# A change to a kernel

A Trainium2 kernel in raw Bass. Each change is traced through the code before it is run; then its result is given, and at the end why.

## The inputs

The reference program's inputs, by name, type and shape:

~~~text
L0_attn_x: float32 [16, 512, 128]
L0_attn_ln1_g: float32 [128]
L0_attn_ln1_b: float32 [128]
L0_attn_WQ: float32 [128, 128]
L0_attn_bQ: float32 [128]
L0_attn_WK: float32 [128, 128]
L0_attn_bK: float32 [128]
L0_attn_WV: float32 [128, 128]
L0_attn_bV: float32 [128]
L0_attn_WO: float32 [128, 128]
L0_attn_bO: float32 [128]
L0_attn_Wg: float32 [128, 128]
L0_attn_bg: float32 [128]
L0_attn_A: float32 [64]
L0_attn_Bw: float32 [128, 64]
L0_attn_Cw: float32 [64, 128]
L0_attn_ln2_g: float32 [128]
L0_attn_ln2_b: float32 [128]
L0_attn_W1: float32 [128, 512]
L0_attn_b1: float32 [512]
L0_attn_W2: float32 [512, 128]
L0_attn_b2: float32 [128]
L0_ffn_norm_weight: float32 [128]
L0_ffn_gate_weight: bfloat16 [8, 128]
L0_ffn_gate_bias: bfloat16 [8]
L0_ffn_mlp1_weight: bfloat16 [8, 256, 128]
L0_ffn_mlp1_bias: bfloat16 [8, 256]
L0_ffn_mlp2_weight: bfloat16 [8, 128, 128]
L0_ffn_mlp2_bias: bfloat16 [8, 128]
~~~

## The kernel

This version passes the check below. Parts that the changes do not touch are left out, as marked.

~~~python
from contextlib import ExitStack
import numpy as np
import concourse.bass as bass
from concourse import mybir
ALU = mybir.AluOpType
ACT = mybir.ActivationFunctionType
AX = mybir.AxisListType
F32 = mybir.dt.float32
BF16 = mybir.dt.bfloat16
B, T, D = 16, 512, 128
P = 128
NT = T // P
H, DH = 16, 8
NPAIR = H // 2
HG = 4
NG = H // HG
NCH = NG * NT
N = 64
DFF = 512
NJ = DFF // P
E, I = 8, 128
VW = 32
NPART = 3
SHIFT = 6 * DH
# ... lines 25 to 28 left out
NEG = -1e30
TIE = -1e-37
CONSTS = 4
class Signal:
    def __init__(self, sem, per):
        self.sem, self.per = sem, per
def build(nc, a, out):
    with ExitStack() as ctx:
        def sb(name, shape, dt=F32):
            return ctx.enter_context(nc.sbuf_tensor(name, shape, dt))
        def signal(name, per):
            return Signal(ctx.enter_context(nc.semaphore(name)), per)
        ps = ctx.enter_context(nc.psum_tensor("ps", [P, 8, 512], F32))
        def bank(k):
            return ps[:, k, :]
        def bank_t(k):
            return ps[:, k, :].rearrange("p (t d) -> p t d", t=NT)
# ... lines 46 to 49 left out
        ident = sb("ident", [P, P])
        identb = sb("identb", [P, P], BF16)
        mask = sb("mask", [P, 2, 2 * P], BF16)
        sel = sb("sel", [P, E, P], BF16)
        tie = sb("tie", [P, E, E])
        half = sb("half", [P, NT])
        zrow = sb("zrow", [NPART, T], BF16)
        wq, wk, wv, wo, wg = (sb(n, [P, P]) for n in ("wq", "wk", "wv", "wo", "wg"))
        bw = sb("bw", [P, P])
        cw = sb("cw", [P, P])
        ncw = sb("ncw", [P, P])
        w1 = sb("w1", [P, DFF])
        w2 = sb("w2", [P, NJ, P])
        cols = {n: sb(n, [P, 1]) for n in ("ln1_g", "ln1_b", "bQ", "bK", "ln2_g", "ln2_b")}
        b1c = sb("b1c", [P, NJ])
        acol = sb("acol", [P, 1])
        rows = {n: sb("row_" + n, [P, P]) for n in ("bV", "bg", "b2", "nw")}
        gbias_b = sb("gbias_b", [P, E], BF16)
        gbias = sb("gbias", [P, E])
# ... lines 69 to 71 left out
        mb_b = sb("mb_b", [P, E, 2], BF16)
        mbias = sb("mbias", [P, E, 2])
        b2st = sb("b2st", [P, P], BF16)
        xl = sb("xl", [P, 2, NT, D])
        stats = sb("stats", [P, NT, 6])
        mv = sb("mv", [P, NT, 2])
        r1, r1t, vv, r2, sq, sqm, rs = (sb(n, [P, NT]) for n in ("r1", "r1t", "vv", "r2", "sq", "sqm", "rs"))
        vt = sb("vt", [P, NT])
        xn = sb("xn", [P, 2, NT, D])
        xc = sb("xc", [P, 2, NT, D], BF16)
        junk = sb("junk", [P, NT, D], BF16)
        h0 = sb("h0", [P, NT, D])
        nf = sb("nf", [P, NT, D], BF16)
        hT = sb("hT", [P, T])
        nfT = sb("nfT", [P, 2, T], BF16)
        nfn = sb("nfn", [P, T], BF16)
        qp = sb("qp", [P, NPART, T], BF16)
        kp = sb("kp", [P, NPART, T], BF16)
        qr = sb("qr", [P, T])
        kr = sb("kr", [P, T])
        qz = [sb(f"qz{i}", [P, NPAIR, 2, T], BF16) for i in range(2)]
        kd = [sb(f"kd{i}", [P, NPAIR, T], BF16) for i in range(2)]
        va = sb("va", [P, 2, NT, H, VW])
        st = sb("st", [P, 2, T])
# ... lines 96 to 100 left out
        nmT = sb("nmT", [NPART * H, T], BF16)
# ... lines 102 to 121 left out
        cp = sb("cp", [P, NT, P], BF16)
# ... lines 123 to 134 left out
        h2T = sb("h2T", [P, T])
        hid = sb("hid", [P, NJ, T])
        sres = sb("sres", [P, NT, D])
        ga = sb("ga", [P, 2, T])
        warm = sb("warm", [P, NT])
        lin = sb("lin", [P, 2, T])
        gc = sb("gc", [P, 2, T])
        act_t = sb("act_t", [P, 3, T])
        cb = sb("cb", [P, NT, D], BF16)
        z = sb("z", [P, NT, D], BF16)
# ... lines 145 to 152 stand in the diff
        consts = signal("consts", 1)
        x_in = signal("x_in", 16)
        xr_in = signal("xr_in", 16)
        xn_copied = signal("xn_copied", 16)
        xc_copied = signal("xc_copied", 16)
        stacks_in = signal("stacks_in", 16 * 6)
        qk_out = signal("qk_out", 16 * 6)
        nm_out = signal("nm_out", 16)
        shift_in = signal("shift_in", 16 * 2)
        out_st = signal("out_st", 16)
        stats_ok = signal("stats_ok", 2)
        mv_ok = signal("mv_ok", 1)
        r1_step = signal("r1_step", 2)
        r2_step = signal("r2_step", 4)
        xn_ok = signal("xn_ok", 2)
        xc_ok = signal("xc_ok", 1)
        sq_ok = signal("sq_ok", 2)
        rs_step = signal("rs_step", 2)
        h0_ok = signal("h0_ok", NT)
        nf_ok = signal("nf_ok", 2)
        hT_ps = signal("hT_ps", 1)
        hT_ok = signal("hT_ok", 1)
        q_ps = signal("q_ps", 1)
        k_ps = signal("k_ps", 1)
        v_ps = signal("v_ps", 1)
        u_ps = signal("u_ps", 1)
        g_ps = signal("g_ps", 1)
        qkhi_ok = signal("qkhi_ok", 2)
        qkr_ok = signal("qkr_ok", 2)
        qkmid_ok = signal("qkmid_ok", 2)
        qklo_ok = signal("qklo_ok", 2)
        v_ok = signal("v_ok", 1)
        st_ok = signal("st_ok", 1)
# ... lines 186 to 191 left out
        nmT_ok = signal("nmT_ok", 1)
        sT_ps = signal("sT_ps", NCH)
        exp_ok = signal("exp_ok", NCH)
        pt_ok = signal("pt_ok", NCH)
        pv_ps = signal("pv_ps", NCH)
# ... lines 197 to 203 left out
        cw_ps = signal("cw_ps", 1)
# ... lines 205 to 241 left out
        def apart(eng, b):
            if not isinstance(b, int):
                eng.sem_inc(spare[eng], 1)
        def set_spare(eng, name):
            spare[eng] = ctx.enter_context(nc.semaphore(name))
# ... lines 247 to 253 stand in the diff
        def row_of(v):
            return v.rearrange("(o d) -> o d", o=1).broadcast_to([P, v.shape[0]])
        def col_of(v, n=1):
            return v.rearrange("(j p) -> p j", j=n)
        WEIGHTS = [
            (wq[:], a["WQ"]), (wk[:], a["WK"]), (wv[:], a["WV"]), (wo[:], a["WO"]), (wg[:], a["Wg"]),
            (w1[:], a["W1"]), (w2[:], a["W2"].rearrange("(j p) d -> p j d", j=NJ)),
            *((cols[n][:], col_of(a[n])) for n in cols),
            (b1c[:], col_of(a["b1"], NJ)), (acol[0:N, :], col_of(a["A"])),
# ... lines 263 to 271 stand in the diff
            (ncw[N:N + 1, :], a["bO"].rearrange("(o d) -> o d", o=1)),
# ... lines 273 to 286 stand in the diff
            return tensor[b] if isinstance(b, int) else tensor[bass.ds(b, 1)].rearrange("o p t d -> (o p) t d")
        block = ctx.enter_context(nc.Block())
        def schedule(eng, body):
# ... lines 290 to 293 left out
                body(2 * pair + 1, 1)
            for b in range(B - 2, B + 1):
                body(b, b % 2)
# ... lines 297 to 315 stand in the diff
                    sp.wait_ge(*done(ob_ok, b - 1))
# ... lines 317 to 326 stand in the diff
                        sp.wait_ge(*done(qklo_ok, b + 2, n + 1))
                        for first, count in ((0, 3), (3, 2), (5, 1)):
# ... lines 329 to 340 stand in the diff
                        first = 64 * par
                        sp.dma_start(qz[q][first + SHIFT:first + SHIFT + NPART, :, par],
                                     zrow[:].unsqueeze(1).to_broadcast([NPART, NPAIR, T])).then_inc(stacks_in.sem, 16)
# ... lines 344 to 349 stand in the diff
                    sp.dma_start(xnr[:], xn[:, 1 - q]).then_inc(xn_copied.sem, 16)
                    sp.wait_ge(*done(xc_ok, b + 1))
                    sp.wait_ge(*done(z_ok, b))
                    sp.dma_start(xcr[:], xc[:, 1 - q]).then_inc(xc_copied.sem, 16)
            schedule(sp, body)
# ... lines 355 to 363 stand in the diff
                        src = m1raw[:, 2 * k + c // 2, c % 2, :]
                    else:
                        src = m2raw[:, 4 * (k - 4) + c, :]
                    mm = nc.tensor.transpose(bank_bf(k)[:, P * c:P * (c + 1)], src, identb[:])
                mm.then_inc(expert_ps.sem, 1)
            all_set(pe)
            def score_t(b, q, n):
                g, j = n // NT, n % NT
                if n == 0:
                    pe.wait_ge(*done(stacks_in, b))
                    pe.wait_ge(*done(shift_in, b))
# ... lines 375 to 382 left out
                for pr in range(2):
                    p = 2 * g + pr
                    o = bank(2 * (n % 2) + pr).rearrange("p (r q) -> p r q", r=2)[:, :, 0:w_q]
                    mm = nc.tensor.matmul(o, kd[q][:, p, P * j:P * (j + 1)], qz[q][:, p, :, P * j:P * j + w_q],
# ... lines 387 to 405 left out
            def values(b, q, n):
# ... lines 407 to 416 left out
                for c in range(HG):
                    mm = nc.tensor.matmul(ps[32 * c:32 * (c + 1), 6, P * j:P * j + w_q], va[:, q, j, HG * g + c, :],
# ... lines 419 to 421 left out
            def turn_out(b, g):
# ... lines 423 to 427 left out
                for t in range(NT):
                    mm = nc.tensor.transpose(bank_t(7)[:, t], ot[:, P * t:P * (t + 1)], ident[:])
                mm.then_inc(ott_ps.sem, 1)
            def turn4(k, src):
                for t in range(NT):
                    mm = nc.tensor.transpose(k[:, P * t:P * (t + 1)], src(t), identb[:] if src(t).dtype == BF16 else ident[:])
# ... lines 434 to 439 stand in the diff
                    if main and n < NCH:
                        score_t(b, q, n)
                    if nxt and n < NCH:
                        score(b + 1, 1 - q, n, 1)
                    if main and 3 <= n < NCH + 3:
# ... lines 445 to 469 stand in the diff
                    for t in range(NT):
                        mm = nc.tensor.transpose(bank_bf(5)[0:NPART * H, P * t:P * (t + 1)], nm[:, t].rearrange("p r h -> p (r h)"), identb[:])
                    mm.then_inc(nm_ps.sem, 1)
                    pe.wait_ge(*done(route, b + 1))
                    turn4(bank_bf2(5), lambda t: cp[:, t]).then_inc(cT_ps.sem, 1)
                if nx2:
                    if not main:
                        pe.wait_ge(*done(gpre_ok, b + 1))
                    for t in range(NT):
                        mm = nc.tensor.matmul(bank_t(4)[:, t], hT[:, P * t:P * (t + 1)], wg[:], start=True, stop=True)
                    mm.then_inc(g_ps.sem, 1)
                if main:
# ... lines 482 to 487 left out
                    for t in range(NT):
                        mm = nc.tensor.matmul(bank_t(6)[:, t], st[:, q, P * t:P * (t + 1)], ncw[:], start=t == 0, stop=False,
# ... lines 490 to 527 left out
                if main:
# ... lines 529 to 531 left out
                    for t in range(NT):
                        mm = nc.tensor.matmul(bank_t(6)[:, t], aoT[:, P * t:P * (t + 1)], wo[:], start=False, stop=True,
# ... lines 534 to 559 left out
                    for t in range(NT):
                        for j in range(NJ):
                            if t == 0:
                                pe.wait_ge(*done(hid_ok, b, j + 1))
                            mm = nc.tensor.matmul(bank_t(6)[:, t], hid[:, j, P * t:P * (t + 1)], w2[:, j], start=j == 0, stop=j == NJ - 1)
                    mm.then_inc(w2_ps.sem, 1)
                elif nx2:
                    pe.wait_ge(*done(nf_ok, b + 2))
                    pe.wait_ge(*done(lg_ok, b + 1))
                    router()
                    logits()
            set_spare(pe, "pe_waited")
# ... lines 572 to 577 stand in the diff
                    m2[:, 4 * (k - 4):4 * (k - 3)].rearrange("p e d -> p (e d)")
                nc.scalar.activation(dst, bank_bf(k), ACT.Copy).then_inc(expert_sb.sem, 1)
            all_set(act)
            def body(b, q):
                main, nxt, nx2 = has(b), has(b + 1), has(b + 2)
                if has(b - 1):
                    act.wait_ge(*done(z_ok, b - 1))
                    act.wait_ge(*done(w_ok, b - 2))
                    nc.scalar.activation(zth[:], z[:], ACT.Tanh, scale=0.5).then_inc(zth_ok.sem, 1)
                if nxt:
# ... lines 588 to 593 stand in the diff
                    if main and n < NCH:
                        act.wait_ge(*done(sT_ps, b, n + 1))
                        if n >= NPT:
                            act.wait_ge(*done(pv_ps, b, n - NPT + 1))
                        else:
                            act.wait_ge(*done(pv_ps, b - 1, NCH - NPT + n + 1))
                        w_q = 2 * P if n % NT < NT - 1 else P
                        src = ps[:, 2 * (n % 2):2 * (n % 2) + 2, :].rearrange("p c (r q) -> p (c r) q", r=2)[:, :, 0:w_q]
                        nc.scalar.activation(pt[:, n % NPT, :, 0:w_q], src, ACT.Exp, scale=SCALE).then_inc(exp_ok.sem, 1)
                    if main and n >= 6 and (n - 6) % NT == 0:
                        g = (n - 6) // NT
# ... lines 605 to 633 stand in the diff
                    act.wait_ge(*done(shift_in, b))
                    nc.scalar.activation(nmT[:], bank_bf(5)[0:NPART * H, :], ACT.Copy).then_inc(nmT_ok.sem, 1)
                    act.wait_ge(*done(down_ps, b - 1))
                    nc.scalar.activation(cT[:, 1 - q], bank_bf2(5), ACT.Copy).then_inc(cT_ok.sem, 1)
                def router_in():
# ... lines 639 to 641 left out
                    nc.scalar.activation(nfn[:], bank_bf(6), ACT.Copy).then_inc(nfn_ok.sem, 1)
                if main:
# ... lines 644 to 646 left out
                    for e in range(E):
# ... lines 648 to 660 left out
                        if e == 6:
                            act.wait_ge(*done(h2T_ps, b))
                            act.wait_ge(*done(w1_ps, b - 1))
                            nc.scalar.activation(h2T[:], bank(6), ACT.Identity, bias=cols["ln2_b"][:], scale=cols["ln2_g"][:]).then_inc(h2T_ok.sem, 1)
                    for j, k in enumerate((6, 0, 1, 2)):
# ... lines 666 to 668 left out
                        nc.scalar.activation(hid[:, j], bank(k), ACT.Gelu, bias=b1c[:, j:j + 1]).then_inc(hid_ok.sem, 1)
                    act.wait_ge(*done(down_ps, b))
                    act.wait_ge(*done(z_ok, b - 1))
                    nc.scalar.activation(cb[:], bank_t(7), ACT.Copy).then_inc(cb_ok.sem, 1)
                elif nx2:
                    router_in()
# ... lines 675 to 692 stand in the diff
                    nc.vector.scalar_tensor_tensor(out=zth[:], in0=zth[:], scalar=1.0, in1=z[:], op0=ALU.add, op1=ALU.mult).then_inc(y_ok.sem, 1)
                else:
                    dve.wait_ge(*done(y_ok, b))
                    dve.wait_ge(*done(s_ok, b))
                    nc.vector.scalar_tensor_tensor(out=sres[:], in0=zth[:], scalar=0.5, in1=sres[:], op0=ALU.mult, op1=ALU.mult).then_inc(w_ok.sem, 1)
            def norm_stats(b, q, tiles):
                if tiles[0] == 0:
                    dve.wait_ge(*done(x_in, b))
                    dve.wait_ge(*done(mv_ok, b - 1))
                for t in tiles:
                    bn = nc.vector.bn_stats(stats[:, t], xl[:, q, t])
                bn.then_inc(stats_ok.sem, 1)
            def norm_moments(b):
                dve.wait_ge(*done(stats_ok, b))
                dve.wait_ge(*done(xn_ok, b - 1))
                apart(dve, b)
                for t in range(NT):
                    bn = nc.vector.bn_aggr(mv[:, t], stats[:, t])
                bn.then_inc(mv_ok.sem, 1)
            def norm_x(b, q, tiles):
                if tiles[0] == 0:
                    dve.wait_ge(*done(r1_step, b))
                    dve.wait_ge(*done(xn_copied, b - 2))
                for t in tiles:
                    ts = nc.vector.tensor_scalar(xn[:, q, t], xl[:, q, t], mv[:, t, 0:1], r1[:, t:t + 1], ALU.subtract, ALU.mult)
                ts.then_inc(xn_ok.sem, 1)
            def squares(b, q, tiles):
                if tiles[0] == 0:
                    dve.wait_ge(*done(xc_ok, b))
                    dve.wait_ge(*done(rs_step, b - 1))
                for t in tiles:
                    tr = nc.vector.tensor_tensor_reduce(junk[:, t], xc[:, q, t], xc[:, q, t], 1.0, 0.0, ALU.mult, ALU.add, sq[:, t:t + 1])
                tr.then_inc(sq_ok.sem, 1)
            def norm_f(b, q, tiles):
                if tiles[0] == 0:
                    dve.wait_ge(*done(rs_step, b))
                    dve.wait_ge(*done(nfT_ps, b - 1))
                for t in tiles:
                    ts = nc.vector.scalar_tensor_tensor(out=nf[:, t], in0=xc[:, q, t], scalar=rs[:, t:t + 1], in1=rows["nw"][:],
                                                        op0=ALU.mult, op1=ALU.mult)
                ts.then_inc(nf_ok.sem, 1)
            def route_rank(b):
                dve.wait_ge(*done(lg_ok, b))
                shape = [P, NT, E, E]
# ... lines 737 to 744 left out
            def route_mix(b, part):
# ... lines 746 to 751 left out
                elif part == 1:
# ... lines 753 to 755 left out
                    nc.vector.tensor_tensor(cmb[:], exs[:], zr[:].unsqueeze(2).to_broadcast([P, NT, E]), ALU.mult).then_inc(route.sem, 1)
                elif part == 2:
                    dve.wait_ge(*done(route, b, 9))
                    dve.wait_ge(*done(cT_ps, b - 1))
                    nc.vector.tensor_copy(cp[:, :, 0:E], cmb[:]).then_inc(route.sem, 1)
                    dve.wait_ge(*done(route, b, 10))
                    nc.vector.tensor_tensor(cr[:], cmb[:], cp[:, :, 0:E], ALU.subtract).then_inc(route.sem, 1)
                else:
                    dve.wait_ge(*done(route, b, 11))
# ... lines 765 to 770 stand in the diff
                    dve.wait_ge(*done(lg_ps, b + 2))
# ... lines 772 to 777 stand in the diff
                        step = 2 * n + pr
                        if nxt and n < NCH:
# ... lines 780 to 783 left out
                            src = bank(4 + pr).rearrange("p (r k) -> p r k", r=2)[:, :, lo:]
                            h = HG * g + 2 * pr
# ... lines 786 to 792 stand in the diff
                                norm_moments(b + 2)
                            if step in (12, 13):
                                norm_x(b + 2, q, (0, 1) if step == 12 else (2, 3))
                            if step in (18, 19):
                                squares(b + 2, q, (0, 1) if step == 18 else (2, 3))
                            if step in (26, 28):
                                norm_f(b + 2, q, (0, 1) if step == 26 else (2, 3))
                        if nxt and 8 <= step < 12:
                            route_mix(b + 1, step - 8)
                    if nxt and n == NCH:
# ... lines 803 to 810 left out
                        nc.vector.tensor_tensor(nm[:, :, 2], mr[:], nm[:, :, 1], ALU.subtract).then_inc(nm_step.sem, 1)
                    if main and n >= 8 and (n - 8) % NT == 0:
# ... lines 813 to 816 left out
                        o = bank_t(7).rearrange("p t (h v) -> p t h v", v=VW)
                        dve.wait_ge(*done(ao_ok, b, g))
                        nc.vector.reciprocal(rz[:], o[:, :, :, DH]).then_inc(rz_ok.sem, 1)
# ... lines 820 to 843 stand in the diff
                    nc.vector.tensor_tensor(s1[:], bank_t(5), xnr[:], ALU.add).then_inc(s1_ok.sem, 1)
                    def clip(e):
                        dve.wait_ge(*done(lin_ok, b, e + 1))
                        nc.vector.tensor_scalar(lin[:, e % 2], lin[:, e % 2], 1.0 - LIMIT, 1.0 + LIMIT, ALU.max, ALU.min).then_inc(clip_ok.sem, 1)
                    for e in range(E):
# ... lines 849 to 884 left out
                        if nx2 and e == 4:
                            logits_in()
                elif nx2:
                    logits_in()
# ... lines 889 to 894 stand in the diff
                    dve.wait_ge(*done(xc_copied, b))
                    nc.vector.tensor_tensor(z[:], xcr[:], cb[:], ALU.add).then_inc(z_ok.sem, 1)
                if main:
# ... lines 898 to 900 left out
                    nc.vector.tensor_tensor(sres[:], bank_t(6), x1b[:], ALU.add).then_inc(s_ok.sem, 1)
            set_spare(dve, "dve_waited")
            schedule(dve, body)
# ... lines 904 to 921 stand in the diff
                apart(pool, b)
                nc.gpsimd.tensor_scalar(tmp, src, scale, EPS, ALU.mult, ALU.add).then_inc(step.sem, 1)
                pool.wait_ge(*done(step, b, first + 1))
                nc.gpsimd.tensor_tensor(dst, tmp, half[:], ALU.pow).then_inc(step.sem, 1)
            def body(b, q):
                main, nxt, nx2 = has(b), has(b + 1), has(b + 2)
                for n in range(NCH + 1):
                    if main and n < NCH:
                        s = n % NPT
                        pool.wait_ge(*done(exp_ok, b, n + 1))
                        apart(pool, b)
                        sel1 = nc.gpsimd.affine_select(out=pt[:, s, :, 0:P], in_=pt[:, s, :, 0:P], compare_op=ALU.is_ge, fill=0.0, base=0,
                                                       pattern=[[0, HG], [1, P]], channel_multiplier=-1)
                        if n % NT < NT - 1:
                            sel1 = nc.gpsimd.affine_select(out=pt[:, s, :, P:], in_=pt[:, s, :, P:], compare_op=ALU.is_ge, fill=0.0, base=-1,
                                                           pattern=[[0, HG], [-1, P]], channel_multiplier=1)
                        sel1.then_inc(pt_ok.sem, 1)
                    if n == 1 and has(b - 1):
# ... lines 940 to 942 left out
                        nc.gpsimd.tensor_tensor(ob[:], sres[:], xr[:], ALU.add).then_inc(ob_ok.sem, 1)
                    if nx2 and n == 4:
                        pool.wait_ge(*done(mv_ok, b + 2))
                        inv_root(r1[:], r1t[:], mv[:, :, 1], 1.0, r1_step, b + 2, 0, ((xn_ok, b + 1, None),))
                    if nx2 and n == 6:
                        pool.wait_ge(*done(r1_step, b + 2))
                        nc.gpsimd.tensor_tensor(vv[:], mv[:, :, 1], r1[:], ALU.mult).then_inc(r2_step.sem, 1)
                        pool.wait_ge(*done(r2_step, b + 2, 1))
# ... lines 951 to 956 stand in the diff
                if nx2:
                    for n, (parts, rest) in enumerate(((qp, qr), (kp, kr))):
                        pool.wait_ge(*done(qkr_ok, b + 2, n + 1))
                        apart(pool, b)
                        nc.gpsimd.tensor_scalar(parts[:, 1], rest[:], 1.0, 0.0, ALU.mult, ALU.add).then_inc(qkmid_ok.sem, 1)
                        pool.wait_ge(*done(qkmid_ok, b + 2, n + 1))
                        nc.gpsimd.tensor_tensor(parts[:, 2], rest[:], parts[:, 1], ALU.subtract).then_inc(qklo_ok.sem, 1)
                if main:
# ... lines 965 to 998 left out
~~~

## The check

Each version is built for the chip and then run in the instruction-level simulator with its race detector on. The run must end, and the outputs must be finite and agree with the reference within bounds. A version can fail by a data race, a semaphore race, a deadlock, NaN or inf, wrong values, a read of memory that it has not written, or a refusal by the build. The simulator fills memory that was never written with NaN and refuses most reads of bytes that still belong to an earlier tile.

## Change 1, to the kernel above

~~~diff
--- before.py
+++ after.py
@@ -145,8 +145,11 @@
         zth = sb("zth", [P, NT, D])
         ob = sb("ob", [P, NT, D])
         blank_set = signal("blank_set", 1)
-        pool_set = signal("pool_set", 1)
+        copies_set = signal("copies_set", 1)
+        ident_set = signal("ident_set", 1)
+        masks_set = signal("masks_set", 1)
         weights_in = signal("weights_in", 1)
+        experts_in = signal("experts_in", 1)
         pad_in = signal("pad_in", 1)
         expert_ps = signal("expert_ps", 1)
         expert_sb = signal("expert_sb", 1)
@@ -247,7 +250,7 @@
         def done(signal, batch, count=None):
             value = batch * signal.per + (signal.per if count is None else count)
             if isinstance(value, int) and value <= 0:
-                return consts.sem, CONSTS
+                return blank_set.sem, 1
             return signal.sem, value
         x_d = a["x"].rearrange("b (t p) d -> b p t d", p=P)
         o_d = out.rearrange("b (t p) d -> b p t d", p=P)
@@ -263,9 +266,11 @@
             (rows["bV"][:], row_of(a["bV"])), (rows["bg"][:], row_of(a["bg"])),
             (rows["b2"][:], row_of(a["b2"])), (rows["nw"][:], row_of(a["norm_weight"])),
             (gbias_b[:], row_of(a["gate_bias"])), (gw[:], a["gate_weight"].rearrange("e h -> h e")),
+            (mb_b[:], a["mlp1_bias"].rearrange("e (i s) -> i e s", s=2)),
+        ]
+        EXPERTS = [
             (m1raw[:], a["mlp1_weight"].rearrange("e (i s) h -> i e s h", s=2)),
             (m2raw[:], a["mlp2_weight"].rearrange("e h i -> h e i")),
-            (mb_b[:], a["mlp1_bias"].rearrange("e (i s) -> i e s", s=2)),
         ]
         PADDED = [
             (bw[:, 0:N], a["Bw"]), (cw[0:N, :], a["Cw"]),
@@ -273,14 +278,17 @@
             *((b2st[E * c:E * (c + 1), :], a["mlp2_bias"]) for c in range(NPART)),
         ]
         BLANKS = [
-            (mask[:], 0.0), (sel[:], 0.0), (tie[:], 0.0), (half[:], -0.5), (zrow[:], 0.0),
-            (ident[:], 0.0), (identb[:], 0.0), (bw[:], 0.0), (cw[:], 0.0), (ncw[:], 0.0), (b2st[:], 0.0),
-            (st[:], 0.0), (va[:], 0.0), (cp[:], 0.0), *((q[:], 0.0) for q in qz),
+            (half[:], -0.5), (ident[:], 0.0), (identb[:], 0.0), (bw[:], 0.0), (cw[:], 0.0), (ncw[:], 0.0), (b2st[:], 0.0),
+            (mask[:], 0.0), (tie[:], 0.0), (sel[:], 0.0),
         ]
-        ONES = [
-            *((k[32 * r:32 * (r + 1)], 1.0) for k in kd for r in (1, 3)),
-            (st[N:N + 1], 1.0), *((va[:, i, :, :, DH:DH + 1], 1.0) for i in range(2)),
+        two_ones = float(np.array([0x3F803F80], np.uint32).view(np.float32)[0])
+        LATER_BLANKS = [
+            (qz[0][:], 0.0), (kd[0][:].rearrange("p n t -> p (n t)").bitcast(F32), two_ones),
+            (zrow[:], 0.0), (cp[:], 0.0), (st[:], 0.0), (va[:], 0.0),
         ]
+        ONES = [(st[N:N + 1], 1.0), *((va[:, i, :, :, DH:DH + 1], 1.0) for i in range(2))]
+        ALL_BLANKS = len(BLANKS) + len(LATER_BLANKS)
+        N_MASKS = 3 + NPART
         qk_d = nc.dram_tensor("qk_parts", (2, P, 6, T), BF16, kind="Internal").ap()
         nm_d = nc.dram_tensor("minus_maxima", (NPART * H, T), BF16, kind="Internal").ap()
         def at(tensor, b):
@@ -297,19 +305,23 @@
         def has(b, lo=0):
             return not isinstance(b, int) or lo <= b < B
         def all_set(eng):
-            for s, n in ((blank_set, len(BLANKS) + len(ONES)), (pool_set, 9), (weights_in, 16 * len(WEIGHTS)),
-                         (pad_in, 16 * len(PADDED)), (expert_sb, 6), (consts, CONSTS)):
+            for s, n in ((blank_set, ALL_BLANKS + len(ONES)), (copies_set, 2), (ident_set, 2), (weights_in, 16 * len(WEIGHTS)),
+                         (pad_in, 16 * len(PADDED)), (consts, CONSTS)):
                 eng.wait_ge(s.sem, n)
+        def start(b, which):
+            return isinstance(b, int) and b == which
         @block.sync
         def _(sp):
+            sp.dma_start(xl[:, 0], at(x_d, 0)).then_inc(x_in.sem, 16)
             for dst, src in WEIGHTS:
                 sp.dma_start(dst, src, allow_slow_non_contiguous=True).then_inc(weights_in.sem, 16)
             sp.wait_ge(blank_set.sem, len(BLANKS))
             for dst, src in PADDED:
                 sp.dma_start(dst, src).then_inc(pad_in.sem, 16)
-            all_set(sp)
             def body(b, q):
-                if has(b + 2):
+                if start(b, -2):
+                    sp.dma_start(xl[:, 1], at(x_d, 1)).then_inc(x_in.sem, 16)
+                elif has(b + 2) and not start(b, -1):
                     sp.wait_ge(*done(xn_ok, b))
                     sp.dma_start(xl[:, q], at(x_d, b + 2)).then_inc(x_in.sem, 16)
                 if has(b - 1):
@@ -317,10 +329,8 @@
                     sp.dma_start(at(o_d, b - 1), ob[:]).then_inc(out_st.sem, 16)
                 if has(b):
                     sp.dma_start(xr[:], at(x_d, b)).then_inc(xr_in.sem, 16)
-                if has(b + 1):
-                    sp.wait_ge(*done(nmT_ok, b + 1))
-                    sp.wait_ge(*done(shift_in, b))
-                    sp.dma_start(nm_d, nmT[:]).then_inc(nm_out.sem, 16)
+                if start(b, -2):
+                    all_set(sp)
                 if has(b + 2):
                     sp.wait_ge(*done(stacks_in, b + 1))
                     for n, parts in enumerate((qp, kp)):
@@ -329,12 +339,6 @@
                             src = parts[:, 0:count] if n else \
                                 parts[:, 3 - count:4 - count].to_broadcast([P, count, T])
                             sp.dma_start(qk_d[n, :, first:first + count], src).then_inc(qk_out.sem, 16)
-                if has(b + 1):
-                    sp.wait_ge(*done(nm_out, b + 1))
-                    for par in range(2):
-                        sp.dma_start(qz[1 - q][64 * par + SHIFT:64 * par + SHIFT + NPART, :, par],
-                                     nm_d.rearrange("(r p two) t -> two r p t", r=NPART, two=2)[par]).then_inc(shift_in.sem, 16)
-                if has(b + 2):
                     sp.wait_ge(*done(sT_ps, b))
                     sp.wait_ge(*done(qk_out, b + 2))
                     for par in range(2):
@@ -344,6 +348,14 @@
                         for n, dst in enumerate((qz[q][first:first + SHIFT, :, par], kd[q][first:first + SHIFT])):
                             src = qk_d[n].rearrange("(p two d) c t -> two (d c) p t", two=2, d=DH)[par]
                             sp.dma_start(dst, src).then_inc(stacks_in.sem, 16)
+                if has(b + 1):
+                    sp.wait_ge(*done(nmT_ok, b + 1))
+                    sp.wait_ge(*done(shift_in, b))
+                    sp.dma_start(nm_d, nmT[:]).then_inc(nm_out.sem, 16)
+                    sp.wait_ge(*done(nm_out, b + 1))
+                    for par in range(2):
+                        sp.dma_start(qz[1 - q][64 * par + SHIFT:64 * par + SHIFT + NPART, :, par],
+                                     nm_d.rearrange("(r p two) t -> two r p t", r=NPART, two=2)[par]).then_inc(shift_in.sem, 16)
                 if has(b + 1):
                     sp.wait_ge(*done(xn_ok, b + 1))
                     sp.wait_ge(*done(x1_ok, b))
@@ -355,9 +367,8 @@
             sp.wait_ge(*done(out_st, B - 1))
         @block.tensor
         def _(pe):
-            pe.wait_ge(blank_set.sem, len(BLANKS) + len(ONES))
-            pe.wait_ge(pool_set.sem, 9)
-            pe.wait_ge(weights_in.sem, 16 * len(WEIGHTS))
+            pe.wait_ge(ident_set.sem, 2)
+            pe.wait_ge(experts_in.sem, 16 * len(EXPERTS))
             for k in range(6):
                 for c in range(4):
                     if k < 4:
@@ -434,6 +445,31 @@
                 return mm
             def body(b, q):
                 main, nxt, nx2 = has(b), has(b + 1), has(b + 2)
+                def turn_h0():
+                    pe.wait_ge(*done(h0_ok, b + 2))
+                    if main:
+                        pe.wait_ge(*done(exp_ok, b, NCH))
+                    else:
+                        for s in (st_ok, qkr_ok, v_ok):
+                            pe.wait_ge(*done(s, b + 1))
+                    turn4(bank(0), lambda t: h0[:, t]).then_inc(hT_ps.sem, 1)
+                def project_qk():
+                    pe.wait_ge(*done(hT_ok, b + 2))
+                    nc.tensor.matmul(bank(1), wq[:], hT[:], start=True, stop=True).then_inc(q_ps.sem, 1)
+                    nc.tensor.matmul(bank(2), wk[:], hT[:], start=True, stop=True).then_inc(k_ps.sem, 1)
+                def project_uv():
+                    nc.tensor.matmul(bank(0), bw[:], hT[:], start=True, stop=True).then_inc(u_ps.sem, 1)
+                    for t in range(NT):
+                        mm = nc.tensor.matmul(bank_t(3)[:, t], hT[:, P * t:P * (t + 1)], wv[:], start=True, stop=True)
+                    mm.then_inc(v_ps.sem, 1)
+                if start(b, -2):
+                    pe.wait_ge(expert_sb.sem, 6)
+                if nx2 and not main:
+                    turn_h0()
+                    project_qk()
+                    project_uv()
+                if start(b, -1):
+                    pe.wait_ge(masks_set.sem, N_MASKS)
                 for n in range(NCH + 4):
                     if nxt and n < NCH:
                         score(b + 1, 1 - q, n, 0)
@@ -445,25 +481,14 @@
                         values(b, q, n - 3)
                     if main and n >= 7 and (n - 7) % NT == 0 and n < NCH + 3:
                         turn_out(b, (n - 7) // NT)
-                    if nx2 and n == NCH:
-                        pe.wait_ge(*done(h0_ok, b + 2))
-                        if main:
-                            pe.wait_ge(*done(exp_ok, b, NCH))
-                        else:
-                            for s in (st_ok, qkr_ok, v_ok):
-                                pe.wait_ge(*done(s, b + 1))
-                        turn4(bank(0), lambda t: h0[:, t]).then_inc(hT_ps.sem, 1)
-                    if nx2 and n == NCH + 2:
-                        pe.wait_ge(*done(hT_ok, b + 2))
-                        nc.tensor.matmul(bank(1), wq[:], hT[:], start=True, stop=True).then_inc(q_ps.sem, 1)
-                        nc.tensor.matmul(bank(2), wk[:], hT[:], start=True, stop=True).then_inc(k_ps.sem, 1)
+                    if nx2 and main and n == NCH:
+                        turn_h0()
+                    if nx2 and main and n == NCH + 2:
+                        project_qk()
                 if main:
                     turn_out(b, NG - 1)
-                if nx2:
-                    nc.tensor.matmul(bank(0), bw[:], hT[:], start=True, stop=True).then_inc(u_ps.sem, 1)
-                    for t in range(NT):
-                        mm = nc.tensor.matmul(bank_t(3)[:, t], hT[:, P * t:P * (t + 1)], wv[:], start=True, stop=True)
-                    mm.then_inc(v_ps.sem, 1)
+                if nx2 and main:
+                    project_uv()
                 if nxt:
                     pe.wait_ge(*done(nm_step, b + 1))
                     apart(pe, b)
@@ -572,6 +597,11 @@
             schedule(pe, body)
         @block.scalar
         def _(act):
+            for dst, src in EXPERTS:
+                act.dma_start(dst, src).then_inc(experts_in.sem, 16)
+            for n, turns in enumerate((qz, kd)):
+                act.wait_ge(blank_set.sem, len(BLANKS) + n + 1)
+                nc.scalar.activation(turns[1][:], turns[0][:], ACT.Copy).then_inc(copies_set.sem, 1)
             for k in range(6):
                 act.wait_ge(expert_ps.sem, k + 1)
                 dst = m1[:, 2 * k:2 * k + 2].rearrange("p e s i -> p (e s i)") if k < 4 else \
@@ -588,6 +618,29 @@
                     act.wait_ge(*done(gpre_ok, b + 1))
                     act.wait_ge(*done(x1_ok, b - 1))
                     nc.scalar.activation(gth[:, 1 - q], gpre[:], ACT.Tanh, scale=0.5).then_inc(gth_ok.sem, 1)
+                def cast_x():
+                    act.wait_ge(*done(xn_ok, b + 2))
+                    act.wait_ge(*done(xc_copied, b))
+                    nc.scalar.activation(xc[:, q], xn[:, q], ACT.Copy).then_inc(xc_ok.sem, 1)
+                def norm_h(t):
+                    act.wait_ge(*done(r2_step, b + 2))
+                    act.wait_ge(*done(hT_ps, b + 1))
+                    nc.scalar.activation(h0[:, t], xn[:, q, t], ACT.Copy, scale=r2[:, t:t + 1]).then_inc(h0_ok.sem, 1)
+                def hT_in():
+                    act.wait_ge(*done(hT_ps, b + 2))
+                    act.wait_ge(*done(g_ps, b + 1))
+                    nc.scalar.activation(hT[:], bank(0), ACT.Identity, bias=cols["ln1_b"][:], scale=cols["ln1_g"][:]).then_inc(hT_ok.sem, 1)
+                def qk_in():
+                    act.wait_ge(*done(qk_out, b + 1))
+                    for n, (signal_ps, dst, bias) in enumerate(((q_ps, qp, "bQ"), (k_ps, kp, "bK"))):
+                        act.wait_ge(*done(signal_ps, b + 2))
+                        nc.scalar.activation(dst[:, 0], bank(1 + n), ACT.Identity, bias=cols[bias][:]).then_inc(qkhi_ok.sem, 1)
+                if nx2 and not main:
+                    cast_x()
+                    for t in range(NT):
+                        norm_h(t)
+                    hT_in()
+                    qk_in()
                 if main:
                     nc.scalar.activation(warm[:], half[:], ACT.Exp)
                 for n in range(NCH + 4):
@@ -605,29 +658,19 @@
                         act.wait_ge(*done(pv_ps, b, NT * (g + 1)))
                         act.wait_ge(*done(ott_ps, b, g))
                         nc.scalar.activation(ot[:], bank(6), ACT.Copy).then_inc(ot_ok.sem, 1)
-                    if nx2 and n == 7:
-                        act.wait_ge(*done(xn_ok, b + 2))
-                        act.wait_ge(*done(xc_copied, b))
-                        nc.scalar.activation(xc[:, q], xn[:, q], ACT.Copy).then_inc(xc_ok.sem, 1)
-                    if nx2 and 10 <= n < 10 + NT:
-                        t = n - 10
-                        act.wait_ge(*done(r2_step, b + 2))
-                        act.wait_ge(*done(hT_ps, b + 1))
-                        nc.scalar.activation(h0[:, t], xn[:, q, t], ACT.Copy, scale=r2[:, t:t + 1]).then_inc(h0_ok.sem, 1)
+                    if nx2 and main and n == 7:
+                        cast_x()
+                    if nx2 and main and 10 <= n < 10 + NT:
+                        norm_h(n - 10)
                     if nxt and n == 1:
                         act.wait_ge(*done(route, b + 1, 4))
                         nc.scalar.activation(ex[:], ld[:], ACT.Exp).then_inc(ex_ok.sem, 1)
-                    if nx2 and n == NCH:
-                        act.wait_ge(*done(hT_ps, b + 2))
-                        act.wait_ge(*done(g_ps, b + 1))
-                        nc.scalar.activation(hT[:], bank(0), ACT.Identity, bias=cols["ln1_b"][:], scale=cols["ln1_g"][:]).then_inc(hT_ok.sem, 1)
+                    if nx2 and main and n == NCH:
+                        hT_in()
                     if main and n == NCH:
                         nc.scalar.activation(warm[:], half[:], ACT.Gelu_apprx_sigmoid)
-                if nx2:
-                    act.wait_ge(*done(stacks_in, b + 1))
-                    for n, (signal_ps, dst, bias) in enumerate(((q_ps, qp, "bQ"), (k_ps, kp, "bK"))):
-                        act.wait_ge(*done(signal_ps, b + 2))
-                        nc.scalar.activation(dst[:, 0], bank(1 + n), ACT.Identity, bias=cols[bias][:]).then_inc(qkhi_ok.sem, 1)
+                if nx2 and main:
+                    qk_in()
                 if nxt:
                     act.wait_ge(*done(nm_ps, b + 1))
                     act.wait_ge(*done(cT_ps, b + 1))
@@ -675,18 +718,6 @@
             schedule(act, body)
         @block.vector
         def _(dve):
-            for dst, value in BLANKS:
-                nc.vector.memset(dst, value).then_inc(blank_set.sem, 1)
-            dve.wait_ge(blank_set.sem, len(BLANKS))
-            for dst, value in ONES:
-                nc.vector.memset(dst, value).then_inc(blank_set.sem, 1)
-            dve.wait_ge(weights_in.sem, 16 * len(WEIGHTS))
-            dve.wait_ge(pad_in.sem, 16 * len(PADDED))
-            nc.vector.tensor_scalar(ncw[0:N, :], cw[0:N, :], -1.0, None, ALU.mult).then_inc(consts.sem, 1)
-            nc.vector.tensor_copy(mbias[:, :, 0:1], mb_b[:, :, 0:1]).then_inc(consts.sem, 1)
-            nc.vector.tensor_scalar(mbias[:, :, 1:2], mb_b[:, :, 1:2], 1.0, None, ALU.add).then_inc(consts.sem, 1)
-            nc.vector.tensor_copy(gbias[:], gbias_b[:]).then_inc(consts.sem, 1)
-            all_set(dve)
             def finish(b, part):
                 if part == 0:
                     dve.wait_ge(*done(zth_ok, b))
@@ -765,6 +796,25 @@
                     nc.vector.tensor_copy(cp[:, :, E:2 * E], cr[:]).then_inc(route.sem, 1)
                     dve.wait_ge(*done(route, b, 12))
                     nc.vector.tensor_tensor(cp[:, :, 2 * E:3 * E], cr[:], cp[:, :, E:2 * E], ALU.subtract).then_inc(route.sem, 1)
+            for dst, value in BLANKS:
+                nc.vector.memset(dst, value).then_inc(blank_set.sem, 1)
+            norm_stats(0, 0, (0, 1))
+            norm_stats(0, 0, (2, 3))
+            norm_moments(0)
+            for dst, value in LATER_BLANKS:
+                nc.vector.memset(dst, value).then_inc(blank_set.sem, 1)
+            dve.wait_ge(blank_set.sem, ALL_BLANKS)
+            for dst, value in ONES:
+                nc.vector.memset(dst, value).then_inc(blank_set.sem, 1)
+            norm_x(0, 0, (0, 1))
+            norm_x(0, 0, (2, 3))
+            dve.wait_ge(weights_in.sem, 16 * len(WEIGHTS))
+            dve.wait_ge(pad_in.sem, 16 * len(PADDED))
+            nc.vector.tensor_scalar(ncw[0:N, :], cw[0:N, :], -1.0, None, ALU.mult).then_inc(consts.sem, 1)
+            nc.vector.tensor_copy(mbias[:, :, 0:1], mb_b[:, :, 0:1]).then_inc(consts.sem, 1)
+            nc.vector.tensor_scalar(mbias[:, :, 1:2], mb_b[:, :, 1:2], 1.0, None, ALU.add).then_inc(consts.sem, 1)
+            nc.vector.tensor_copy(gbias[:], gbias_b[:]).then_inc(consts.sem, 1)
+            all_set(dve)
             def body(b, q):
                 main, nxt, nx2 = has(b), has(b + 1), has(b + 2)
                 def logits_in():
@@ -772,6 +822,36 @@
                     dve.wait_ge(*done(route, b + 1))
                     nc.vector.tensor_tensor(lg[:], bank(6)[:, T // 2:T // 2 + NT * E].rearrange("p (t e) -> p t e", e=E),
                                             gbias[:].unsqueeze(1).to_broadcast([P, NT, E]), ALU.add).then_inc(lg_ok.sem, 1)
+                def qk_rest():
+                    for n, (hi, rest, bias) in enumerate(((qp, qr, "bQ"), (kp, kr, "bK"))):
+                        dve.wait_ge(*done(qkhi_ok, b + 2, n + 1))
+                        dve.wait_ge(*done(qklo_ok, b + 1, n + 1))
+                        nc.vector.scalar_tensor_tensor(out=rest[:], in0=bank(1 + n), scalar=cols[bias][:], in1=hi[:, 0],
+                                                       op0=ALU.add, op1=ALU.subtract).then_inc(qkr_ok.sem, 1)
+                def v_in():
+                    dve.wait_ge(*done(v_ps, b + 2))
+                    dve.wait_ge(*done(pv_ps, b))
+                    shape = [P, NT, H, DH]
+                    nc.vector.tensor_tensor(va[:, q, :, :, 0:DH], bank_t(3).rearrange("p t (h v) -> p t h v", v=DH),
+                                            rows["bV"][:].rearrange("p (h v) -> p h v", v=DH).unsqueeze(1).to_broadcast(shape), ALU.add).then_inc(v_ok.sem, 1)
+                def recur():
+                    dve.wait_ge(*done(u_ps, b + 2))
+                    dve.wait_ge(*done(cw_ps, b))
+                    nc.vector.tensor_tensor_scan(st[0:N, q], acol[0:N, :].to_broadcast([N, T]), bank(0)[0:N], 0.0, ALU.mult, ALU.add).then_inc(st_ok.sem, 1)
+                if nx2 and not main:
+                    if not start(b, -2):
+                        norm_stats(b + 2, q, (0, 1))
+                        norm_stats(b + 2, q, (2, 3))
+                        norm_moments(b + 2)
+                        norm_x(b + 2, q, (0, 1))
+                        norm_x(b + 2, q, (2, 3))
+                    squares(b + 2, q, (0, 1))
+                    squares(b + 2, q, (2, 3))
+                    norm_f(b + 2, q, (0, 1))
+                    norm_f(b + 2, q, (2, 3))
+                    qk_rest()
+                    recur()
+                    v_in()
                 for n in range(NCH + 5):
                     g, i = n // NT, n % NT
                     for pr in range(2):
@@ -786,7 +866,7 @@
                             nc.vector.tensor_reduce(mx[:, i, h:h + 2], src, AX.X, ALU.max).then_inc(mx_ok.sem, 1)
                         if has(b - 1) and step in (1, 3):
                             finish(b - 1, step // 2)
-                        if nx2:
+                        if nx2 and main:
                             if step in (5, 6):
                                 norm_stats(b + 2, q, (0, 1) if step == 5 else (2, 3))
                             if step == 7:
@@ -820,24 +900,15 @@
                         dve.wait_ge(*done(rz_ok, b, g + 1))
                         nc.vector.tensor_tensor(ao[:, :, HG * DH * g:HG * DH * (g + 1)].rearrange("p t (h v) -> p t h v", v=DH),
                                                 o[:, :, :, 0:DH], rz[:].unsqueeze(3).to_broadcast([P, NT, HG, DH]), ALU.mult).then_inc(ao_ok.sem, 1)
+                if nx2 and main:
+                    qk_rest()
+                    v_in()
                 if nx2:
-                    for n, (hi, rest, bias) in enumerate(((qp, qr, "bQ"), (kp, kr, "bK"))):
-                        dve.wait_ge(*done(qkhi_ok, b + 2, n + 1))
-                        dve.wait_ge(*done(qklo_ok, b + 1, n + 1))
-                        nc.vector.scalar_tensor_tensor(out=rest[:], in0=bank(1 + n), scalar=cols[bias][:], in1=hi[:, 0],
-                                                       op0=ALU.add, op1=ALU.subtract).then_inc(qkr_ok.sem, 1)
-                    dve.wait_ge(*done(v_ps, b + 2))
-                    dve.wait_ge(*done(pv_ps, b))
-                    shape = [P, NT, H, DH]
-                    nc.vector.tensor_tensor(va[:, q, :, :, 0:DH], bank_t(3).rearrange("p t (h v) -> p t h v", v=DH),
-                                            rows["bV"][:].rearrange("p (h v) -> p h v", v=DH).unsqueeze(1).to_broadcast(shape), ALU.add).then_inc(v_ok.sem, 1)
                     dve.wait_ge(*done(g_ps, b + 2))
                     dve.wait_ge(*done(gth_ok, b + 1))
                     nc.vector.tensor_tensor(gpre[:], bank_t(4), rows["bg"][:].unsqueeze(1).to_broadcast([P, NT, D]), ALU.add).then_inc(gpre_ok.sem, 1)
-                if nx2:
-                    dve.wait_ge(*done(u_ps, b + 2))
-                    dve.wait_ge(*done(cw_ps, b))
-                    nc.vector.tensor_tensor_scan(st[0:N, q], acol[0:N, :].to_broadcast([N, T]), bank(0)[0:N], 0.0, ALU.mult, ALU.add).then_inc(st_ok.sem, 1)
+                if nx2 and main:
+                    recur()
                 if main:
                     dve.wait_ge(*done(cw_ps, b))
                     dve.wait_ge(*done(xn_copied, b))
@@ -889,6 +960,8 @@
                 if nx2:
                     dve.wait_ge(*done(nfn_ok, b + 2))
                     nc.vector.tensor_copy(nfT[:, q], nfn[:]).then_inc(nfT_ok.sem, 1)
+                    if start(b, -2):
+                        dve.wait_ge(masks_set.sem, N_MASKS)
                     route_rank(b + 2)
                 if main:
                     dve.wait_ge(*done(cb_ok, b))
@@ -904,18 +977,21 @@
         @block.gpsimd
         def _(pool):
             pool.wait_ge(blank_set.sem, len(BLANKS))
-            sg = lambda i: i.then_inc(pool_set.sem, 1)
             for m in (ident, identb):
-                sg(nc.gpsimd.affine_select(out=m[:], in_=m[:], compare_op=ALU.not_equal, fill=1.0, base=0, pattern=[[-1, P]], channel_multiplier=1))
-            sg(nc.gpsimd.affine_select(out=mask[:, :, 0:P], in_=mask[:, :, 0:P], compare_op=ALU.is_ge, fill=NEG, base=-1, pattern=[[0, 2], [1, P]], channel_multiplier=-1))
-            sg(nc.gpsimd.affine_select(out=mask[:, :, P:], in_=mask[:, :, P:], compare_op=ALU.is_ge, fill=NEG, base=0, pattern=[[0, 2], [-1, P]], channel_multiplier=1))
-            sg(nc.gpsimd.affine_select(out=tie[:], in_=tie[:], compare_op=ALU.is_ge, fill=TIE, base=0, pattern=[[-1, E], [1, E]], channel_multiplier=0))
-            for c in range(NPART):
-                if c:
-                    pool.wait_ge(pool_set.sem, 5 + c)
-                sg(nc.gpsimd.affine_select(out=sel[:], in_=sel[:], compare_op=ALU.not_equal, fill=1.0, base=-E * c, pattern=[[-1, E], [0, P]], channel_multiplier=1))
-            sg(nc.gpsimd.tensor_copy(vt[:], half[:]))
-            all_set(pool)
+                nc.gpsimd.affine_select(out=m[:], in_=m[:], compare_op=ALU.not_equal, fill=1.0, base=0, pattern=[[-1, P]],
+                                        channel_multiplier=1).then_inc(ident_set.sem, 1)
+            def masks():
+                nc.gpsimd.affine_select(out=mask[:, :, 0:P], in_=mask[:, :, 0:P], compare_op=ALU.is_ge, fill=NEG, base=-1, pattern=[[0, 2], [1, P]],
+                                        channel_multiplier=-1).then_inc(masks_set.sem, 1)
+                nc.gpsimd.affine_select(out=mask[:, :, P:], in_=mask[:, :, P:], compare_op=ALU.is_ge, fill=NEG, base=0, pattern=[[0, 2], [-1, P]],
+                                        channel_multiplier=1).then_inc(masks_set.sem, 1)
+                nc.gpsimd.affine_select(out=tie[:], in_=tie[:], compare_op=ALU.is_ge, fill=TIE, base=0, pattern=[[-1, E], [1, E]],
+                                        channel_multiplier=0).then_inc(masks_set.sem, 1)
+                for c in range(NPART):
+                    if c:
+                        pool.wait_ge(masks_set.sem, 3 + c)
+                    nc.gpsimd.affine_select(out=sel[:], in_=sel[:], compare_op=ALU.not_equal, fill=1.0, base=-E * c, pattern=[[-1, E], [0, P]],
+                                            channel_multiplier=1).then_inc(masks_set.sem, 1)
             def inv_root(dst, tmp, src, scale, step, b, first, free):
                 for s, sb_, c in free:
                     pool.wait_ge(*done(s, sb_, c))
@@ -951,6 +1027,8 @@
                         nc.gpsimd.tensor_tensor(vt[:], vv[:], r1[:], ALU.mult).then_inc(r2_step.sem, 1)
                         pool.wait_ge(*done(r2_step, b + 2, 2))
                         inv_root(r2[:], v2t[:], vt[:], 1.0, r2_step, b + 2, 2, ((h0_ok, b + 1, None),))
+                    if start(b, -2) and n == 10:
+                        masks()
                     if nx2 and n == 10:
                         pool.wait_ge(*done(sq_ok, b + 2))
                         inv_root(rs[:], sqm[:], sq[:], 1.0 / D, rs_step, b + 2, 0, ((nf_ok, b + 1, None),))
~~~

### Trace

1. Hunks in order.
- Signals: `pool_set` becomes `copies_set`, `ident_set` and `masks_set`; `experts_in` is new.
- `done`: the fallback for value <= 0 becomes `blank_set` >= 1.
- Lists: `m1raw` and `m2raw` move to `EXPERTS`, `mb_b` stays in `WEIGHTS`; blanks split into 10 and 6; `kd[0]` filled with ones through an F32 bitcast; `ALL_BLANKS` = 16; `N_MASKS` = 6.
- `all_set`, `start`: new lists and a helper.
- SP: `xl[:, 0]` loads first of all, `xl[:, 1]` at the head of body(-2); the `nm_d` part moves behind the stacks part.
- PE: the prologue waits on `ident_set` and `experts_in`; projections are hoisted when not main (banks 0 to 3).
- ACT: issues the `EXPERTS` DMAs, copies `qz[0]`/`kd[0]` to slot 1, hoists its helpers; `qk_in` waits on `qk_out` instead of `stacks_in`.
- DVE: the norm of batch 0 runs among the blanks; prologue bodies are hoisted; a wait on `masks_set` is added.
- Pool: ident first, `masks()` at n == 10 of body(-2); the `vt` copy and `all_set(pool)` are gone.

2. Blank values. 0x3F803F80 is two bf16 ones, a finite F32 near 1.002. `kd[0]` per partition is 8*512 bf16 = 4096 elements, or 2048 F32. Rows 0:48 and 64:112 are overwritten by the stacks DMAs, while the other rows keep 1.0. The old `ONES` gave rows 32:64 and 96:128, of which 48:64 and 112:128 survived. The surviving values are the same.

3. ACT copies. `blank_set` reaches 11 once `qz[0]` is done and 12 once `kd[0]` is done. ACT waits for `len(BLANKS) + n + 1`, thus 11 and 12. All increments come from one strictly FIFO engine, so the thresholds mean those memsets. Can SP write `qz[0]` while ACT reads it? SP calls `all_set(sp)` in body(-2), with `copies_set` >= 2, before the stacks. Closed there.

4. Padded loads. `bw`, `cw`, `ncw` and `b2st` are all in the first 10 blanks, and SP waits for 10 before `PADDED`. `ONES` writes into `st` and `va` follow `dve.wait_ge(blank_set.sem, ALL_BLANKS)`, 16. Both hold.

5. `vt`. Does anything read it before a write now that the copy is gone? At n == 6 `nc.gpsimd.tensor_tensor(vt[:], vv[:], r1[:], ALU.mult)` writes it, and `inv_root` follows a wait on `r2_step` 2. `half` is the first blank, covered by Pool's wait for 10. No unwritten read.

6. Prologue deadlock, body(-2). DVE's `norm_x(0, ...)` waits on `r1_step` >= 2. Pool has no `all_set`, so it reaches n == 4 after `mv_ok` 1 and supplies that. `r2_step` arrives at n == 6. DVE then makes `consts` 4, which ACT, PE and SP need. ACT `cast_x` gives `xc_ok`; DVE `squares` gives `sq_ok` 2; Pool at n == 10 runs `masks()`, then `rs`; DVE runs `norm_f`. PE takes `h0_ok` 4, turns bank 0, ACT writes `hT`, and projections go to 1, 2, 0 and 3. `qk_rest`, `recur` and `v_in` consume them. Pool then raises `qklo_ok` and SP writes `qk_d`. No cycle.

7. Body(-1). PE `turn_h0` waits on `st_ok`, `qkr_ok` and `v_ok` for batch 0, all raised in DVE's body(-2), so banks 0 to 3 are free. `hT_in` waits on `g_ps` for batch 0, issued by PE at the end of body(-2). `qk_in` waits on `qk_out` 96: the six DMA reads of `qp`/`kp` have completed, which frees both; SP issued them in body(-2). `route` 4 for batch 0 comes from `route_rank(0)`. It moves on.

8. Masks. First reader of `mask`: PE scores in body(-1), after `masks_set` >= 6. `tie`: DVE waits for 6 before `route_rank(0)`. `sel` is consumed in PE's main bodies, later in PE's order. The three writes to `sel` wait for 4 and 5. Closed.

9. Expert weights. PE waits for `experts_in` 32, the full total of two DMAs. Bank 0 is reused by `turn_h0` only after `pe.wait_ge(expert_sb.sem, 6)`. Good.

10. SP reorder, middle trip b = 5, q = 1. SP waits on `qklo_ok` for 7 before `nmT_ok` for 6. `qklo_ok` for 7 needs Pool after its loop, DVE `qk_rest` and ACT `qk_in`; ACT waits on `qk_out` for 6, sent in trip 4. None needs `nmT` of 6 sent to `qz[0]`, which is first used by `score_t` of batch 6. The zero row goes to `qz[1]`, the shift to `qz[0]`. In the last trips `has(b + 2)` is false and only the shift part remains. No cycle in printed lines; lines 375 to 382 are not shown.

11. `x_in`, per = 16. The DMAs are now `sp.dma_start(xl[:, 0], at(x_d, 0)).then_inc(x_in.sem, 16)` and, in body(-2), `sp.dma_start(xl[:, 1], at(x_d, 1)).then_inc(x_in.sem, 16)`. The reader is `norm_stats(0, 0, (0, 1))`, with `done(x_in, 0)` = 16. Is the second DMA held until that wait has passed? Between them SP waits only for `blank_set` >= 10. DVE raises the 10th in the memset just before `norm_stats(0, 0, ...)`, so that wait orders nothing about `x_in`. `all_set(sp)`, which depends on DVE's `consts` and hence on `norm_x(0)`, stands after the second DMA.

12. Can the increments mix? DMA engines and completion page of the Trainium skill: completion is not FIFO per issuing queue, and two DMAs in flight on one semaphore can fill each other's count. With 12 increments from the first and 4 from the second, `x_in` is 16 while parts of `xl[:, 0]` are missing. Both move `[128, 4, 128]`, so each spreads over 16 engines; order within each engine does not force all 16 first increments ahead of the second's. `bn_stats` then reads bytes still being written.

13. Was this present before? The old body(-2) loaded batch 0 and then waited on `qklo_ok` for 0, which follows DVE's passing 16. Only body(-1) loaded batch 1. In the loop, trip b loads b+2 after trip b-1 waited on `qklo_ok` for b+1, again after consumption. The printed old waits kept a single `x_in` DMA outstanding; the new head of body(-2) is the first place with two. The later wait for 32 asks for the full total and is sound.

14. Weighing. No deadlock, unwritten read or wrong value was found in the printed lines. The fault is at the first DVE wait on `x_in`: increments of either load can satisfy 16. It exists however fast the blanks run, since no edge orders the wait before the second load. A detector that takes a queue's DMAs as finishing in order would miss it. The forecast is a semaphore race on `x_in`, with the data race on `xl[:, 0]` as its consequence.

Verdict before the run: it fails with a semaphore race (chance of passing: 30 in 100).

### Result

The version failed with a semaphore race.

~~~text
SemaphoreRace: SP (I-82) increments semaphore 110:x_in from 16 to 32 and is not ordered after DVE (I-4761)'s wait for it >= 16, which can be met by SP (I-52) (incremented it to 16) and also by this update: on hardware the wait may pass after either.
~~~

## Trying a fix

Steps 11 and 12 found it: SP (I-52) is the load of `xl[:, 0]` that raises 110:x_in to 16, SP (I-82) the load of `xl[:, 1]` that raises it to 32, and DVE (I-4761) the wait for 16 in `norm_stats(0, 0, (0, 1))`.

~~~diff
--- before.py
+++ after.py
@@ -321,4 +321,5 @@
             def body(b, q):
                 if start(b, -2):
+                    sp.wait_ge(*done(x_in, 0))
                     sp.dma_start(xl[:, 1], at(x_d, 1)).then_inc(x_in.sem, 16)
                 elif has(b + 2) and not start(b, -1):
~~~

`done(x_in, 0)` is 16, so SP issues the second load only after every increment of the first; no increment of the second can then stand in for one that DVE counts. The first load depends on nothing, so the wait adds no cycle. Batch 2's load follows `qklo_ok` for batch 1, hence DVE's wait for 32. What remains is a fault hidden behind this one, perhaps in a bank's order that rests on left-out lines. Chance of passing: 77 in 100.

The patched version passed the check.

The pass bears out the race on `x_in`, though the patched version was not run on a chip. The patch cures it: SP sees the whole count of the first load before it issues the second. It gives up the overlap of these two loads and keeps the rest of the change. The printed lines show no other place to mend. The forecast's doubt about a bank's order was a guess at left-out lines; no fault showed there.

## Why change 1 failed

For a wait for at least a count, an increment that it did not count is safe when it is ordered after the wait, or after the increments that the wait counted. The second load was ordered after neither; the added wait supplies the latter. The DMA page of the Trainium skill gives the reason: engines finish independently. Before the change, SP's wait on `qklo_ok` of batch 0 kept the loads apart. By that page a chip could be harmed too: `bn_stats` may read parts of `xl[:, 0]` that have not landed. That is not run.

The trace in hindsight. The forecast before the first run was right. Step 11 decided it, step 12 gave the mechanism, and step 13 the protection in the old code. The result names the same semaphore and settles the doubt. Step 8's words on where `mask`, `tie` and `sel` are read rest on left-out lines, as does step 7's claim that `route_rank(0)` supplies `route` 4; step 10 leaves lines open. Step 10 is too broad on the last trips: of b = 14, 15 and 16 only b = 14 passes `has(b + 1)`, so the shift part remains in that trip alone.

To carry over. When a change moves a DMA load and a wait counts only the earlier loads on its semaphore, check that each later load on that semaphore is issued after that wait has passed, or after the full count of the earlier loads has arrived; a wait on something that depends on neither does not order it. A wait for the total of all the loads needs no such order between them.
